# A change to a kernel

A Trainium2 kernel in raw Bass. Each change is traced through the code before it is run; then its result is given, and at the end why.

## The inputs

From the reference program:

~~~python
kernel_name = 'mk_adj_resnorm_d2_adj_r2_c3e8ef'
_drawn_inputs = setup_inputs
def setup_inputs(seed: int=0):
    np.random.seed(seed)
    _w = jnp.asarray
    def _rec_inputs():
        import jax
        import jax.numpy as jnp
        _gk = jax.random.key(seed)
        x = -0.000929 + 1 * jax.random.normal(jax.random.fold_in(_gk, 1), (8192, 128), jnp.float32)
        _a = jax.random.bernoulli(jax.random.fold_in(_gk, 2), 0.000244141, (8192, 8192))
        _a = jnp.logical_or(_a, jnp.swapaxes(_a, -1, -2))
        _a = jnp.logical_or(_a, jnp.eye(8192, dtype=bool))
        _af = _a.astype(jnp.float32)
        _af = _af * jax.random.uniform(jax.random.fold_in(_gk, 3), (8192, 8192), jnp.float32, 0.05, 1)
        adj = _af
        return (x, adj)
    x, adj = _rec_inputs()
    def _L0_gnn_setup():
        import jax, jax.numpy as jnp
        import numpy as np
        OVERFLOW_MARGIN = 1e-08
        N, D, OUT = (4096, 128, 128)
        key = jax.random.key(seed)
        k1, k2, k3 = jax.random.split(key, 3)
        values = jax.random.normal(k1, (N, D), dtype=jnp.float32)
        adjacency = jax.random.uniform(k2, (N, N), dtype=jnp.float32)
        W = jax.random.normal(k3, (D, OUT), dtype=jnp.float32) * 0.05
        b = jnp.zeros((OUT,), dtype=jnp.float32)
        return {'values': values, 'adjacency': adjacency, 'W': W, 'b': b}
    _L0_gnn_all = _L0_gnn_setup()
    _L0_gnn_in = {k: v for k, v in _L0_gnn_all.items() if k in ('W', 'b')}
    del _L0_gnn_all
    def _L1_gnn_setup():
        import jax, jax.numpy as jnp
        import numpy as np
        N = 8192
        C = 128
        F = 128
        key = jax.random.key(seed)
        k1, k2, k3, k4 = jax.random.split(key, 4)
        X = jax.random.normal(k1, (N, C), dtype=jnp.float32)
        adj = jax.random.uniform(k2, (N, N), dtype=jnp.float32)
        W = jax.random.normal(k3, (C, F), dtype=jnp.float32) * 0.05
        b = jax.random.normal(k4, (F,), dtype=jnp.float32) * 0.05
        return {'X': X, 'adj': adj, 'W': W, 'b': b}
    _L1_gnn_all = _L1_gnn_setup()
    _L1_gnn_in = {k: v for k, v in _L1_gnn_all.items() if k in ('W', 'b')}
    del _L1_gnn_all
    return {'x': x, 'adj': adj, 'L0_gnn_W': _L0_gnn_in['W'], 'L0_gnn_b': _L0_gnn_in['b'], 'L1_gnn_W': _L1_gnn_in['W'], 'L1_gnn_b': _L1_gnn_in['b']}
def setup_inputs(seed=0):
    import zlib
    import numpy as np
    out = dict(_drawn_inputs(seed))
    spreads = {'L0_gnn_b': (0.0, 0.1)}
    factors = {}
    for name, (base, spread) in spreads.items():
        noise = np.random.default_rng([zlib.crc32(name.encode()), seed]).standard_normal(out[name].shape)
        drawn = base * np.exp(spread * noise) if base else spread * noise
        out[name] = jnp.asarray(drawn.astype(out[name].dtype))
    for name, factor in factors.items():
        out[name] = (out[name] * factor).astype(out[name].dtype)
    return out
~~~

## The kernel

This version passes the check below. Parts that the changes do not touch are left out, as marked.

~~~python
from contextlib import ExitStack
import concourse.bass as bass
from concourse import mybir
P = 128
N = 8192
T = 512
Q = T // P
NB = N // T
TILE = Q * T
HALF = TILE // 2
HQ = Q // 2
NEAR = [3] * NB
FAR_PARTS = 4
OWN_SLOTS = 3
LENT1_SLOTS = 16
LENT3_SLOTS = 6
RING = 4
MORE = 2
AHEAD = {1: 0, 2: 0, 3: 1}
BANKS = 6
SCALE_LAG = 1
SPLIT_LAG = 2
TURN_EVERY, TURN1_LAG, FEATURES1_LAG = 2, 3, 1
ROWS3 = [r for k in range(NB // 2) for r in (NB - 1 - k, k)]
ALU = mybir.AluOpType
ACT = mybir.ActivationFunctionType
AX = mybir.AxisListType
F32 = mybir.dt.float32
F32R = mybir.dt.float32r
def held(j):
    return min(j, NEAR[j])
def early(i, j):
    return i + held(j) >= j
def far_width(i):
    return T * len([j for j in range(i, NB) if not early(i, j)])
def far_pieces(i, t):
    width, out = far_width(i), []
    for q in range(Q):
        first, last = max(q * width, t * TILE), min((q + 1) * width, (t + 1) * TILE)
        if first < last:
            out.append((q, t - q * width // TILE, first - t * TILE, last - t * TILE))
    return out
def row_order(i):
    left = [(1, i, j) for j in range(i)]
    wait = [(1, i, j) for j in range(i, NB) if early(i, j)]
    far = [(0, i, t) for t in range(far_width(i) // T)]
    spread = sorted([((k + 0.5) / len(left), e) for k, e in enumerate(left)] +
                    [((k + 0.5) / len(far), e) for k, e in enumerate(far)])
    return [e for _, e in spread] + wait
def up(i):
    return NB - 1 - i
class Plan:
    def __init__(self):
        self.loads = [e for i in range(NB) for e in row_order(i)]
        self.loads += [(2, i, j) for i in reversed(range(NB - 1)) for j in reversed(range(i + 1, NB))]
        self.loads += [(3, i, j) for i in ROWS3 for j in reversed(range(i + 1))]
        number = {key: n for n, key in enumerate(self.loads)}
        self.takes, self.pe_before = [], {}
        needs, order = [], []
        def take(sweep, i, j, layers, scaled=False):
            n = number[(sweep, i, j)]
            late = NB * (j + 1) + SCALE_LAG
            needs.append(max(n, min(late, NB * NB - 1) if scaled else 0, needs[-1] if needs else 0))
            order.append(max(n, late if scaled else 0, order[-1] if order else 0))
            self.takes.append((n, i, j, layers))
        def scaled_takes(i):
            for k in range(held(i) + 1):
                take(1, i - k, i, (0,), scaled=True)
        for i in range(NB):
            done = i == 0
            for j in range(i):
                if not done and (number[(1, i, j)] > i * NB + SCALE_LAG or j == i - 1):
                    scaled_takes(i - 1)
                    done = True
                take(1, i, j, (0,))
            self.pe_before.setdefault(len(self.takes), []).extend([("features0", i), ("degree", i)])
        scaled_takes(NB - 1)
        for sweep, i, j in self.loads[NB * NB:]:
            take(sweep, i, j, (0, 1) if sweep == 2 and not early(i, j) else (1,))
        self.end = len(self.takes)
        self.needs = needs
        self.group = []
        first, self.last = {}, {}
        for u, (n, i, j, layers) in enumerate(self.takes):
            of = {}
            for layer in layers:
                kind = ("early0" if early(i, j) else "late0") if layer == 0 else ("right1" if j > i else "left1")
                g = of[layer] = (kind, i)
                first.setdefault(g, u)
                self.last[g] = u
            self.group.append(of)
        self.first = first
        feature_needed = {}
        for u, (_, i, j, layers) in enumerate(self.takes):
            if 1 in layers:
                feature_needed.setdefault(j, u)
        self.late_rows = [i for i in reversed(range(NB)) if ("late0", i) in first]
        self.turn0, self.turn1, self.features1 = {}, {}, {}
        before = -TURN_EVERY
        for i in reversed(range(NB)):
            end = self.last[("late0", i) if i in self.late_rows else ("early0", i)]
            need = feature_needed[i]
            before = self.turn0[i] = min(max(end + 2, before + TURN_EVERY), need)
            self.turn1[i] = min(before + TURN1_LAG, need)
            self.features1[i] = min(self.turn1[i] + FEATURES1_LAG, need)
        self.empty = {g: u + 1 for g, u in self.last.items()}
        for i in range(NB):
            if i not in self.late_rows:
                self.empty[("early0", i)] = max(self.turn0[i] - 1, self.last[("early0", i)] + 1)
        self.turn_out = {}
        for m, i in enumerate(ROWS3):
            g = ("left1", i)
            if m >= 2:
                self.empty[g] = max(self.empty[g], self.turn_out[ROWS3[m - 2]])
            self.turn_out[i] = self.empty[g] + 1
            if m >= 1:
                self.turn_out[i] = max(self.turn_out[i], self.turn_out[ROWS3[m - 1]] + 2)
        for table, kind in ((self.turn0, "turn0"), (self.turn1, "turn1"), (self.features1, "features1")):
            for i in reversed(range(NB)):
                self.pe_before.setdefault(min(table[i], self.end), []).append((kind, i))
        for i in ROWS3:
            self.pe_before.setdefault(min(self.turn_out[i], self.end), []).append(("turn_out", i))
        self.bank, self.bank_turn = {}, {}
        ends, used = [-1] * BANKS, [0] * BANKS
# ... lines 125 to 130 left out
        lo_order = []
        for u, (n, i, j, layers) in enumerate(self.takes):
            key = (order[u] + SPLIT_LAG, 0.3)
            lo_order.append(max(key, lo_order[-1] if lo_order else key))
        self.take_of = {n: u for u, (n, _, _, _) in enumerate(self.takes)}
        last_late0 = max(self.last[g] for g in self.last if g[0] == "late0")
        self.lent_again = last_late0
        self.natives = len([u for u in self.takes if self.loads[u[0]][0] == 1])
        holds = [None] * (OWN_SLOTS + LENT1_SLOTS + LENT3_SLOTS)
        self.slot, self.held_before = [], []
        for n, (sweep, i, j) in enumerate(self.loads):
# ... lines 142 to 146 left out
            def free_at(s):
                m = holds[s]
                if m is None:
                    return -1 if s < OWN_SLOTS + LENT1_SLOTS else needs[last_late0]
                if m not in self.take_of:
                    return m
                return needs[self.take_of[m]]
# ... lines 154 to 158 left out
        self.buffer, self.half_before, where = [], [], {}
        for u, (n, _, _, _) in enumerate(self.takes):
            sweep = self.loads[n][0]
            ring = [(0, b) for b in range(RING)] + ([(sweep, b) for b in range(MORE)] if sweep == 3 else [])
            for half in range(2):
                if u < self.natives:
                    self.buffer.append(None)
                    self.half_before.append(None)
                    continue
                first_use = 2 * self.natives - 1, 2 * last_late0 + 1
                b = min(ring, key=lambda b: where.get(b, first_use[b[0] == 3]))
                self.buffer.append(b)
                self.half_before.append(where.get(b, first_use[b[0] == 3]))
                where[b] = 2 * u + half
        self.landings, seen = [], [0] * len(holds)
        self.summed, self.far_summed, total, far_total = [], [], 0, 0
        for n, (sweep, i, j) in enumerate(self.loads):
# ... lines 176 to 182 left out
        def ahead(k, sub):
            return k + AHEAD[self.loads[self.takes[k][0]][0]] if sub and k < self.end else k
        def hi_key(k, sub):
            k = ahead(k, sub)
            return (order[k], 0.25, k, sub) if k < self.end else (inf, 0, k, sub)
        def lo_key(k, sub):
            k = ahead(k, sub)
            return (*lo_order[k], k, sub) if k < self.end else (inf, 0, k, sub)
        act, dve, pool = [], [], []
        for u in range(self.natives, self.end):
            act.append((hi_key(u, 0), "high", u))
            dve.append((lo_key(u, 0), "low", u))
        for n in range(NB * NB):
            if self.loads[n][0] == 1:
                dve.append(((n, 0, 0, 0), "sum", n))
            else:
                act.append(((n, 0, 0, 0), "far", n))
        self.splits = [j for j in reversed(range(NB)) if any(not early(i, j) for i in range(j))]
        for j in self.splits:
            at = number[(2, max(i for i in range(j) if not early(i, j)), NB - 1)] - 2
            act.append(((at, 0.2, 0, 0), "split_high", j))
            dve.append(((at + SPLIT_LAG, 0.31, 0, 0), "split_low", j))
        for i in range(NB):
            row = NB * (i + 1)
            dve.append(((row - 1, 0.4, 0, 0), "fold", i))
            dve.append(((row, 0.1, 0, 0), "take_degree", i))
            act.append(((row, 0.15, 0, 0), "root", i))
            dve.append(((row + SCALE_LAG, 0.2, 0, 0), "make_scale", i))
            dve.append(((row + SCALE_LAG, 0.21, 0, 0), "features0", i))
        for g in self.last:
            k = self.empty[g]
            (act if g[0] in ("early0", "right1") else dve).append(
                ((hi_key if g[0] in ("early0", "right1") else lo_key)(k, 1), "empty_" + g[0], g[1]))
            if g[0] == "right1" or (g[0] == "early0" and g[1] in self.late_rows):
                pool.append(((k, 2, 0), "store_" + g[0], g[1]))
        for i in reversed(range(NB)):
            k0, k1, k2 = self.turn0[i], self.turn1[i], self.features1[i]
            split = min(k0 + 1, k1)
            dve.append((lo_key(k0, 3), "add_x", i))
            act.append((hi_key(split, 4), "root_x1", i))
            dve.append((lo_key(split, 5), "make_x1", i))
            act.append((hi_key(k1, 6), "x1_columns", i))
            act.append((hi_key(k2, 7), "features1_high", i))
            dve.append((lo_key(k2, 8), "features1_low", i))
            pool.append(((split, 5, 0), "store_x1", i))
            free = self.turn0[i + 2] if i + 2 < NB else self.first[("early0", NB - 1)]
            if i + 2 >= NB:
                free = self.last[("early0", NB - 1)] - 1
            pool.append(((max(k0 - 5, free), 9, up(i)), "load_x", i))
        for m, i in enumerate(ROWS3):
            k = self.turn_out[i]
            dve.append((lo_key(k, 3), "add_x1", i))
            act.append((hi_key(k + 1, 4), "root_out", i))
            dve.append((lo_key(k + 1, 5), "make_out", i))
            pool.append(((k + 1, 5, 0), "store_out", i))
            free = self.turn_out[ROWS3[m - 2]] if m >= 2 else self.features1[0]
            pool.append(((max(self.empty[("left1", i)] - 6, free), 9, m), "load_x1", i))
        self.act = [e[1:] for e in sorted(act)]
        self.dve = [e[1:] for e in sorted(dve)]
        self.pool = [e[1:] for e in sorted(pool)]
    def nth(self, engine, kinds):
        return {(kind, i): m for m, (kind, i) in enumerate(e for e in engine if e[0] in kinds)}
def gnn_kernel(
    nc: bass.Bass,
    x_rows: bass.AP,
# ... lines 248 to 257 left out
):
    plan = Plan()
    loads, takes, end = plan.loads, plan.takes, plan.end
    SLOTS = OWN_SLOTS + LENT1_SLOTS + LENT3_SLOTS
    with ExitStack() as ctx:
        def sem(name):
            return ctx.enter_context(nc.semaphore(name))
        top = [-(-nc.sbuf_base // 64) * 64]
        def at(offset, name, shape, dtype=F32):
            return nc.alloc_sbuf_tensor_at(name, shape, dtype, offset=offset)
        def take_bytes(nbytes):
            offset = top[0]
            top[0] += -(-nbytes // 64) * 64
            return offset
        def put(name, shape, dtype=F32):
            nbytes = 4
            for d in shape[1:]:
                nbytes *= d
            return at(take_bytes(nbytes), name, shape, dtype)
# ... lines 277 to 283 left out
        low_ring = {0: at(ring_at + RING * HALF * 4, "low0", [P, RING, HALF], F32R)}
        own = put("own", [P, OWN_SLOTS, TILE])
        lent1 = at(feat0_at + feats, "lent1", [P, LENT1_SLOTS, TILE])
        lent3 = at(feat0_at, "lent3", [P, LENT3_SLOTS, TILE])
# ... lines 288 to 303 left out
        x1_t = at(scratch + 24 * T, "x1_t", [P, T])
        y_t = at(scratch + 24 * T, "y_t", [P, 2, T])
        w_sb = put("w_sb", [P, P])
        b_sb = put("b_sb", [P, P])
        ident = put("ident", [P, P])
        ident_r = put("ident_r", [P, P], F32R)
        ones = put("ones", [P, 1])
        scale = put("scale", [P, NB, 2, Q])
        far_parts = put("far_parts", [P, NB, Q, FAR_PARTS])
        far = put("far", [P, Q])
        deg = put("deg", [P, 2, Q])
        root = put("root", [P, 2, Q])
        inv = put("inv", [P, 2, Q])
        margin = put("margin", [P, 2, Q])
        stats = put("stats", [P, Q, 6])
        moments = put("moments", [P, Q, 2])
        var = put("var", [P, Q])
        sdev = put("sdev", [P, Q])
        rstd = put("rstd", [P, Q])
        def raw(n):
            s = plan.slot[n]
            if s < OWN_SLOTS:
                return own[:, s, :]
            s -= OWN_SLOTS
            return lent1[:, s, :] if s < LENT1_SLOTS else lent3[:, s - LENT1_SLOTS, :]
        def high(m):
            ring, b = plan.buffer[m]
            return high_ring[ring][:, b, :]
        def low(m):
            ring, b = plan.buffer[m]
            return low_ring[ring][:, b, :]
        acc = [ctx.enter_context(nc.psum_tensor(f"acc{b}", [P, T], F32)) for b in range(BANKS)]
        turned = ctx.enter_context(nc.psum_tensor("turned", [P, T], F32))
        mixed = ctx.enter_context(nc.psum_tensor("mixed", [P, T], F32))
# ... lines 338 to 357 left out
        degree_done = sem("degree_done")
        deg_ready = sem("deg_ready")
        root_ready = sem("root_ready")
        scale_ready = sem("scale_ready")
        feat0_ready = sem("feat0_ready")
        split_ready = sem("split_ready")
        staged = sem("staged")
        sums_stored = [sem(f"sums_stored{r}") for r in range(2)]
        sums0_ready = sem("sums0_ready")
        turn0_done = sem("turn0_done")
        h_ready = sem("h_ready")
        var_ready = sem("var_ready")
        sdev_ready = sem("sdev_ready")
        x1_ready = sem("x1_ready")
        turn1_done = sem("turn1_done")
        x1_t_ready = sem("x1_t_ready")
        mixed1_done = sem("mixed1_done")
        feat1_high_ready = sem("feat1_high_ready")
        feat1_ready = sem("feat1_ready")
        x1_stored = sem("x1_stored")
        y_t_ready = sem("y_t_ready")
        turn_out_done = sem("turn_out_done")
        z_ready = sem("z_ready")
        out_ready = sem("out_ready")
        out_stored = [sem(f"out_stored{r}") for r in range(2)]
        dve_step = sem("dve_step")
        norm = plan.nth(plan.dve, ("make_x1", "make_out"))
        stage_at = plan.nth([e for e in plan.act if e[0] == "empty_right1" or
                             (e[0] == "empty_early0" and e[1] in plan.late_rows)],
                            ("empty_early0", "empty_right1"))
        third = {i: m for m, i in enumerate(ROWS3)}
        def ring_of_x(i):
            r = up(i) % 2
            loaded = sum(16 * (2 if k in plan.late_rows else 1) for k in range(i, NB) if up(k) % 2 == r)
            return r, loaded
        def ring_of_x1(i):
            r = third[i] % 2
            before = ring_of_x(0 if up(0) % 2 == r else 1)[1]
            loaded = sum(16 * (2 if k != NB - 1 else 1) for k in ROWS3[:third[i] + 1] if third[k] % 2 == r)
            return r, before + loaded
        block = ctx.enter_context(nc.Block())
        @block.sync
        def _(sp):
            sp.dma_start(w_sb[:, :], w0).then_inc(const_landed, 16)
            sp.dma_start(b_sb[:, :], b0.partition_broadcast(P)).then_inc(const_landed, 16)
            for n, (sweep, i, j) in enumerate(loads):
# ... lines 404 to 407 left out
                m = plan.held_before[n]
                if m is not None:
                    if loads[m][0] == 0:
                        sp.wait_ge(far_summed, plan.far_summed[m])
# ... lines 412 to 416 left out
                elif plan.slot[n] >= OWN_SLOTS + LENT1_SLOTS:
                    sp.wait_ge(halves_used, 2 * plan.lent_again + 2)
                source = adj_far[plan.far_summed[n] - 1] if sweep == 0 else adj_tiles[i, j]
                sp.dma_start(raw(n), source).then_inc(tile_landed[plan.slot[n]], 16)
        @block.gpsimd
        def _(pool):
            nc.gpsimd.memset(ident[:, :], 0.0).then_inc(zeroed, 1)
            pool.wait_ge(zeroed, 1)
            nc.gpsimd.affine_select(out=ident[:, :], in_=ident[:, :], compare_op=ALU.not_equal, fill=1.0,
                                    base=0, pattern=[[-1, P]], channel_multiplier=1).then_inc(ident_ready, 1)
            pool.wait_ge(ident_ready, 1)
            nc.gpsimd.tensor_copy(ident_r[:, :], ident[:, :]).then_inc(ident_ready, 1)
            def stored(layer, i):
                m = stage_at[("empty_right1" if layer else "empty_early0", i)]
                pool.wait_ge(sums_stored[m % 2], 16 * (m // 2 + 1))
            for kind, i in plan.pool:
                if kind in ("store_early0", "store_right1"):
                    m = stage_at[(kind.replace("store", "empty"), i)]
                    pool.wait_ge(staged, m + 1)
                    pool.dma_start(sums_rows[int(kind == "store_right1"), i], stage[:, m % 2, :])\
                        .then_inc(sums_stored[m % 2], 16)
                elif kind == "load_x":
                    r, _ = ring_of_x(i)
                    if i >= NB - 2:
                        pool.wait_ge(scale_ready, NB)
                        if i == NB - 1:
                            pool.dma_start(w_sb[:, :], w1).then_inc(const1_landed, 16)
                            pool.dma_start(b_sb[:, :], b1.partition_broadcast(P)).then_inc(const1_landed, 16)
                    else:
                        pool.wait_ge(h_ready, up(i) - 1)
                    pool.dma_start(x_in[:, r], x_rows[i]).then_inc(x_landed[r], 16)
                    if i in plan.late_rows:
                        stored(0, i)
                        pool.wait_ge(turn0_done, up(i) - 1)
# ... lines 451 to 475 left out
        def _(pe):
            for u in range(end + 1):
                for kind, i in plan.pe_before.get(u, []):
                    if kind == "features0":
                        if i == 0:
# ... lines 481 to 496 left out
                    elif kind == "turn0":
                        if i == NB - 1:
                            pe.wait_ge(ident_ready, 2)
                            pe.wait_ge(deg_ready, NB)
                        else:
                            pe.wait_ge(h_ready, up(i))
# ... lines 503 to 547 left out
                if u < plan.natives:
# ... lines 549 to 551 left out
                    for q in range(Q):
                        mm = nc.tensor.matmul(bank, feat0[:, j * Q + q, :], raw(n)[:, q * T:(q + 1) * T],
                                              start=(u == plan.first[g] and q == 0),
                                              stop=(u == plan.last[g] and q == Q - 1))
                        if q % HQ == HQ - 1:
                            mm.then_inc(halves_used, 1)
                    continue
                for half in range(2):
                    a_high, a_low = high(2 * u + half), low(2 * u + half)
                    pe.wait_ge(low_ready, 2 * (u - plan.natives) + half + 1)
                    if half == 1 and u == plan.last.get(("left1", i)):
                        bank = acc[plan.bank[("left1", i)]]
                        for q in range(Q):
# ... lines 565 to 568 left out
                    for layer in layers:
                        g = plan.group[u][layer]
                        for c in range(HQ):
                            q = half * HQ + c
                            chunk = slice(c * T, (c + 1) * T)
                            f_high, f_low = (f[layer][:, j * Q + q, :] for f in (feat_high, feat_low))
# ... lines 575 to 577 left out
                            mm = nc.tensor.matmul(bank, f_low, a_high[:, chunk], start=False,
                                                  stop=(u == plan.last[g] and q == Q - 1))
                    mm.then_inc(halves_used, 1)
        @block.scalar
        def _(act):
            for kind, i in plan.act:
                if kind == "high":
                    n = takes[i][0]
                    act.wait_ge(tile_landed[plan.slot[n]], 16 * plan.landings[n])
                    if i == plan.natives:
                        act.wait_ge(tile_summed, plan.summed[-1])
                        act.wait_ge(far_summed, plan.far_summed[-1])
                    for half in range(2):
                        m = 2 * i + half
                        act.wait_ge(halves_used, plan.half_before[m] + 1)
                        nc.scalar.copy(high(m), raw(n)[:, half * HALF:(half + 1) * HALF])\
                            .then_inc(high_ready, 1)
                elif kind == "far":
# ... lines 596 to 598 left out
                    _, r, t = loads[i]
                    for q, k, first, past in far_pieces(r, t):
                        piece = raw(i)[:, first:past]
                        ins = nc.scalar.activation(piece, piece, ACT.Copy, accum_out=far_parts[:, r, q, k:k + 1])
                    ins.then_inc(far_summed, 1)
                elif kind == "split_high":
                    if i == plan.splits[0]:
                        act.wait_ge(halves_used, 2 * plan.natives)
                        act.wait_ge(tile_summed, plan.summed[-1])
                        act.wait_ge(far_summed, plan.far_summed[-1])
                    nc.scalar.copy(feat_high[0][:, i * Q:(i + 1) * Q, :], feat0[:, i * Q:(i + 1) * Q, :])\
                        .then_inc(split_high_ready, 1)
                elif kind == "root":
                    act.wait_ge(deg_ready, i + 1)
                    nc.scalar.activation(root[:, :, :], deg[:, :, :], ACT.Sqrt).then_inc(root_ready, 1)
                elif kind in ("empty_early0", "empty_right1"):
                    g = (kind[6:], i)
                    b = plan.bank[g]
                    act.wait_ge(halves_used, 2 * plan.last[g] + 2)
                    if (kind, i) in stage_at:
                        m = stage_at[(kind, i)]
                        if m >= 2:
                            act.wait_ge(sums_stored[m % 2], 16 * (m // 2))
                        nc.scalar.copy(stage[:, m % 2, :], acc[b][:, :]).then_inc(bank_emptied[b], 1)
                        act.wait_ge(bank_emptied[b], plan.bank_turn[g] + 1)
                        act.sem_inc(staged, 1)
                    else:
                        if i >= NB - 2:
                            act.wait_ge(scale_ready, NB)
                        else:
                            act.wait_ge(turn0_done, up(i) - 1)
                        nc.scalar.copy(sums_in[:, up(i) % 2, :], acc[b][:, :]).then_inc(bank_emptied[b], 1)
                        act.wait_ge(bank_emptied[b], plan.bank_turn[g] + 1)
                        act.sem_inc(sums0_ready, 1)
                elif kind in ("root_x1", "root_out"):
                    act.wait_ge(var_ready, norm[(kind.replace("root", "make"), i)] + 1)
                    nc.scalar.activation(sdev[:, :], var[:, :], ACT.Sqrt).then_inc(sdev_ready, 1)
                elif kind == "x1_columns":
                    act.wait_ge(turn1_done, up(i) + 1)
                    nc.scalar.copy(x1_t[:, :], mixed[:, :]).then_inc(x1_t_ready, 1)
                elif kind == "features1_high":
                    act.wait_ge(mixed1_done, up(i) + 1)
                    for q in range(Q):
                        ins = nc.scalar.activation(feat_high[1][:, i * Q + q, :], mixed_q[:, q, :], ACT.Copy,
                                                   scale=scale[:, i, 1, q:q + 1])
                    ins.then_inc(feat1_high_ready, 1)
        @block.vector
        def _(dve):
            taken = [0]
            def then(ins):
                taken[0] += 1
                ins.then_inc(dve_step, 1)
                dve.wait_ge(dve_step, taken[0])
            nc.vector.memset(margin[:, 1, :], 0.0)
            nc.vector.memset(margin[:, 0, :], 1e-8)
            nc.vector.memset(far_parts[:, :, :, :], 0.0)
            nc.vector.memset(ones[:, :], 1.0).then_inc(consts_ready, 1)
            dve.wait_ge(consts_ready, 1)
            def heron(dst, square, guess):
                then(nc.vector.tensor_scalar(guess, guess, 1e-30, None, ALU.max))
                then(nc.vector.reciprocal(dst, guess))
                then(nc.vector.tensor_tensor(dst, dst, square, ALU.mult))
                then(nc.vector.tensor_tensor(dst, dst, guess, ALU.add))
            def moments_of_h():
                for q in range(Q):
                    ins = nc.vector.bn_stats(stats[:, q, :], h[:, q, :])
                then(ins)
                for q in range(Q):
                    ins = nc.vector.bn_aggr(moments[:, q, :], stats[:, q, :])
                then(ins)
                nc.vector.tensor_scalar(var[:, :], moments[:, :, 1], 1e-5, None, ALU.add).then_inc(var_ready, 1)
            def normalise(m, dst, done):
                dve.wait_ge(sdev_ready, m + 1)
                heron(rstd[:, :], var[:, :], sdev[:, :])
                then(nc.vector.tensor_scalar(rstd[:, :], rstd[:, :], 0.5, None, ALU.mult))
                then(nc.vector.reciprocal(rstd[:, :], rstd[:, :]))
                for q in range(Q):
                    ins = nc.vector.tensor_scalar(dst[:, q, :], h[:, q, :], moments[:, q, 0:1], rstd[:, q:q + 1],
                                                  ALU.subtract, ALU.mult)
                ins.then_inc(done, 1)
            in_row = 0
            for kind, i in plan.dve:
                if kind == "low":
                    n = takes[i][0]
                    for half in range(2):
                        m = 2 * i + half
                        dve.wait_ge(high_ready, m - 2 * plan.natives + 1)
                        nc.vector.tensor_tensor(low(m), raw(n)[:, half * HALF:(half + 1) * HALF],
                                                high(m).bitcast(F32), ALU.subtract).then_inc(low_ready, 1)
                elif kind == "sum":
# ... lines 689 to 693 left out
                    else:
                        dve.wait_ge(tile_summed, plan.summed[i] - 1)
                        ins = nc.vector.tensor_tensor(run[:, :], run[:, :], raw(i), ALU.add)
                    ins.then_inc(tile_summed, 1)
                    in_row += 1
                elif kind == "fold":
                    in_row = 0
                    dve.wait_ge(tile_summed, plan.summed[NB * (i + 1) - 1])
                    then(nc.vector.tensor_tensor(run[:, :HALF], run[:, :HALF], run[:, HALF:], ALU.add))
                    if i > 0:
                        dve.wait_ge(degree_done, i)
                    nc.vector.tensor_tensor(rowsum[:, :], run[:, :T], run[:, T:HALF], ALU.add).then_inc(row_folded, 1)
                elif kind == "take_degree":
                    dve.wait_ge(degree_done, i + 1)
                    if i > 0:
                        dve.wait_ge(root_ready, i)
                        dve.wait_ge(scale_ready, i)
                    dve.wait_ge(far_summed, plan.far_summed[NB * (i + 1) - 1])
                    then(nc.vector.tensor_reduce(far[:, :], far_parts[:, i, :, :], AX.X, ALU.add))
                    nc.vector.tensor_tensor(deg[:, 0, :], turned[:, 0:Q], far[:, :], ALU.add)
                    nc.vector.scalar_tensor_tensor(out=deg[:, 1, :], in0=turned[:, 0:Q], scalar=1.0, in1=far[:, :],
                                                   op0=ALU.add, op1=ALU.add).then_inc(deg_ready, 1)
                elif kind == "make_scale":
                    dve.wait_ge(mixed0_done, i + 1)
                    if i > 0:
                        dve.wait_ge(feat0_ready, i)
                    for q in range(Q):
                        ins = nc.vector.tensor_tensor(biased[:, q, :], mixed_q[:, q, :], b_sb[:, :], ALU.add)
                    ins.then_inc(mixed0_used, 1)
                    dve.wait_ge(root_ready, i + 1)
                    heron(inv[:, :, :], deg[:, :, :], root[:, :, :])
                    then(nc.vector.scalar_tensor_tensor(out=inv[:, :, :], in0=inv[:, :, :], scalar=0.5,
                                                        in1=margin[:, :, :], op0=ALU.mult, op1=ALU.add))
                    nc.vector.reciprocal(scale[:, i, :, :], inv[:, :, :]).then_inc(scale_ready, 1)
                elif kind == "features0":
                    dve.wait_ge(scale_ready, i + 1)
                    for q in range(Q):
                        ins = nc.vector.tensor_scalar(feat0[:, i * Q + q, :], biased[:, q, :],
                                                      scale[:, i, 0, q:q + 1], None, ALU.mult)
                    ins.then_inc(feat0_ready, 1)
                elif kind == "split_low":
                    k = plan.splits.index(i)
                    dve.wait_ge(split_high_ready, k + 1)
                    rows = slice(i * Q, (i + 1) * Q)
                    nc.vector.tensor_tensor(feat_low[0][:, rows, :], feat0[:, rows, :],
                                            feat_high[0][:, rows, :].bitcast(F32), ALU.subtract).then_inc(split_ready, 1)
                elif kind == "empty_late0":
                    g = ("late0", i)
                    b, (r, loaded) = plan.bank[g], ring_of_x(i)
                    dve.wait_ge(halves_used, 2 * plan.last[g] + 2)
                    dve.wait_ge(x_landed[r], loaded)
                    nc.vector.tensor_tensor(sums_in[:, r, :], sums_in[:, r, :], acc[b][:, :], ALU.add)\
                        .then_inc(bank_emptied[b], 1)
                    dve.wait_ge(bank_emptied[b], plan.bank_turn[g] + 1)
                    dve.sem_inc(sums0_ready, 1)
                elif kind == "add_x":
# ... lines 750 to 754 left out
                    for q in range(Q):
                        ins = nc.vector.scalar_tensor_tensor(
                            out=h[:, q, :], in0=turned_q[:, q, :], scalar=scale[:, i, 0, q:q + 1],
                            in1=x_in[:, r, q, :], op0=ALU.mult, op1=ALU.add)
                    ins.then_inc(h_ready, 1)
                    dve.wait_ge(h_ready, up(i) + 1)
                    moments_of_h()
                elif kind == "make_x1":
                    if i < NB - 1:
                        dve.wait_ge(turn1_done, up(i))
                        dve.wait_ge(x1_stored, 16 * up(i))
                    normalise(norm[(kind, i)], x1, x1_ready)
                elif kind == "features1_low":
                    dve.wait_ge(feat1_high_ready, up(i) + 1)
                    for q in range(Q):
                        ins = nc.vector.scalar_tensor_tensor(
                            out=feat_low[1][:, i * Q + q, :], in0=mixed_q[:, q, :], scalar=scale[:, i, 1, q:q + 1],
                            in1=feat_high[1][:, i * Q + q, :].bitcast(F32), op0=ALU.mult, op1=ALU.subtract)
                    ins.then_inc(feat1_ready, 1)
                elif kind == "empty_left1":
                    g = ("left1", i)
                    b, m, (r, loaded) = plan.bank[g], third[i], ring_of_x1(i)
                    dve.wait_ge(halves_used, 2 * plan.last[g] + 2)
                    if m >= 2:
                        dve.wait_ge(turn_out_done, m - 1)
                    if i == NB - 1:
                        ins = nc.vector.tensor_copy(y_t[:, r, :], acc[b][:, :])
                    else:
                        dve.wait_ge(x_landed[r], loaded)
                        ins = nc.vector.tensor_tensor(y_t[:, r, :], acc[b][:, :], sums_in[:, r, :], ALU.add)
                    ins.then_inc(bank_emptied[b], 1)
                    dve.wait_ge(bank_emptied[b], plan.bank_turn[g] + 1)
                    dve.sem_inc(y_t_ready, 1)
                elif kind == "add_x1":
# ... lines 789 to 802 left out
                    nc.vector.scalar_tensor_tensor(out=h[:, :, :], in0=z[:, :, :], scalar=0.0,
                                                   in1=x_in[:, r], op0=ALU.max, op1=ALU.add).then_inc(z_ready, 1)
                    dve.wait_ge(z_ready, 2 * m + 2)
                    moments_of_h()
                elif kind == "make_out":
# ... lines 808 to 810 left out
                    else:
                        for r in range(2):
                            dve.wait_ge(sums_stored[r], 16 * len([k for k in stage_at.values() if k % 2 == r]))
                    normalise(norm[(kind, i)], o[:, m % 2], out_ready)
def kernel(x, adj, L0_gnn_W, L0_gnn_b, L1_gnn_W, L1_gnn_b):
# ... lines 816 to 832 left out
    args = [nc.dram_tensor(name, a.shape, F32, kind="ExternalInput").ap() for name, a in arrays.items()]
    args.append(nc.dram_tensor("out_rows", (NB, P, Q, P), F32, kind="ExternalOutput").ap())
    args.append(nc.dram_tensor("x1_rows", (NB, P, Q, P), F32, kind="Internal").ap())
    args.append(nc.dram_tensor("sums_rows", (2, NB, P, T), F32, kind="Internal").ap())
# ... lines 837 to 841 left out
~~~

## The check

Each version is built for the chip and then run in the instruction-level simulator with its race detector on. The run must end, and the outputs must be finite and agree with the reference within bounds. A version can fail by a data race, a semaphore race, a deadlock, NaN or inf, wrong values, a read of memory that it has not written, or a refusal by the build. The simulator fills memory that was never written with NaN and refuses most reads of bytes that still belong to an earlier tile.

## Change 1, to the kernel above

~~~diff
--- before.py
+++ after.py
@@ -55,7 +55,7 @@
         self.loads += [(2, i, j) for i in reversed(range(NB - 1)) for j in reversed(range(i + 1, NB))]
         self.loads += [(3, i, j) for i in ROWS3 for j in reversed(range(i + 1))]
         number = {key: n for n, key in enumerate(self.loads)}
-        self.takes, self.pe_before = [], {}
+        self.takes, self.pe_before, self.degree_at = [], {}, []
         needs, order = [], []
         def take(sweep, i, j, layers, scaled=False):
             n = number[(sweep, i, j)]
@@ -74,6 +74,7 @@
                     done = True
                 take(1, i, j, (0,))
             self.pe_before.setdefault(len(self.takes), []).extend([("features0", i), ("degree", i)])
+            self.degree_at.append(len(self.takes))
         scaled_takes(NB - 1)
         for sweep, i, j in self.loads[NB * NB:]:
             take(sweep, i, j, (0, 1) if sweep == 2 and not early(i, j) else (1,))
@@ -206,7 +207,7 @@
             row = NB * (i + 1)
             dve.append(((row - 1, 0.4, 0, 0), "fold", i))
             dve.append(((row, 0.1, 0, 0), "take_degree", i))
-            act.append(((row, 0.15, 0, 0), "root", i))
+            pool.append(((self.degree_at[i], 0, 0), "root", i))
             dve.append(((row + SCALE_LAG, 0.2, 0, 0), "make_scale", i))
             dve.append(((row + SCALE_LAG, 0.21, 0, 0), "features0", i))
         for g in self.last:
@@ -219,7 +220,7 @@
             k0, k1, k2 = self.turn0[i], self.turn1[i], self.features1[i]
             split = min(k0 + 1, k1)
             dve.append((lo_key(k0, 3), "add_x", i))
-            act.append((hi_key(split, 4), "root_x1", i))
+            pool.append(((split, 4, 0), "rstd_x1", i))
             dve.append((lo_key(split, 5), "make_x1", i))
             act.append((hi_key(k1, 6), "x1_columns", i))
             act.append((hi_key(k2, 7), "features1_high", i))
@@ -232,7 +233,7 @@
         for m, i in enumerate(ROWS3):
             k = self.turn_out[i]
             dve.append((lo_key(k, 3), "add_x1", i))
-            act.append((hi_key(k + 1, 4), "root_out", i))
+            pool.append(((k + 1, 4, 0), "rstd_out", i))
             dve.append((lo_key(k + 1, 5), "make_out", i))
             pool.append(((k + 1, 5, 0), "store_out", i))
             free = self.turn_out[ROWS3[m - 2]] if m >= 2 else self.features1[0]
@@ -313,12 +314,13 @@
         far = put("far", [P, Q])
         deg = put("deg", [P, 2, Q])
         root = put("root", [P, 2, Q])
+        half = put("half", [P, 2, Q])
+        minus_half = put("minus_half", [P, Q])
         inv = put("inv", [P, 2, Q])
         margin = put("margin", [P, 2, Q])
         stats = put("stats", [P, Q, 6])
         moments = put("moments", [P, Q, 2])
         var = put("var", [P, Q])
-        sdev = put("sdev", [P, Q])
         rstd = put("rstd", [P, Q])
         def raw(n):
             s = plan.slot[n]
@@ -367,7 +369,8 @@
         turn0_done = sem("turn0_done")
         h_ready = sem("h_ready")
         var_ready = sem("var_ready")
-        sdev_ready = sem("sdev_ready")
+        rstd_ready = sem("rstd_ready")
+        powers_ready = sem("powers_ready")
         x1_ready = sem("x1_ready")
         turn1_done = sem("turn1_done")
         x1_t_ready = sem("x1_t_ready")
@@ -426,6 +429,9 @@
                                     base=0, pattern=[[-1, P]], channel_multiplier=1).then_inc(ident_ready, 1)
             pool.wait_ge(ident_ready, 1)
             nc.gpsimd.tensor_copy(ident_r[:, :], ident[:, :]).then_inc(ident_ready, 1)
+            nc.gpsimd.memset(half[:, :, :], 0.5).then_inc(powers_ready, 1)
+            nc.gpsimd.memset(minus_half[:, :], -0.5).then_inc(powers_ready, 1)
+            pool.wait_ge(powers_ready, 2)
             def stored(layer, i):
                 m = stage_at[("empty_right1" if layer else "empty_early0", i)]
                 pool.wait_ge(sums_stored[m % 2], 16 * (m // 2 + 1))
@@ -435,6 +441,12 @@
                     pool.wait_ge(staged, m + 1)
                     pool.dma_start(sums_rows[int(kind == "store_right1"), i], stage[:, m % 2, :])\
                         .then_inc(sums_stored[m % 2], 16)
+                elif kind == "root":
+                    pool.wait_ge(deg_ready, i + 1)
+                    nc.gpsimd.tensor_tensor(root[:, :, :], deg[:, :, :], half[:, :, :], ALU.pow).then_inc(root_ready, 1)
+                elif kind in ("rstd_x1", "rstd_out"):
+                    pool.wait_ge(var_ready, norm[(kind.replace("rstd", "make"), i)] + 1)
+                    nc.gpsimd.tensor_tensor(rstd[:, :], var[:, :], minus_half[:, :], ALU.pow).then_inc(rstd_ready, 1)
                 elif kind == "load_x":
                     r, _ = ring_of_x(i)
                     if i >= NB - 2:
@@ -608,9 +620,6 @@
                         act.wait_ge(far_summed, plan.far_summed[-1])
                     nc.scalar.copy(feat_high[0][:, i * Q:(i + 1) * Q, :], feat0[:, i * Q:(i + 1) * Q, :])\
                         .then_inc(split_high_ready, 1)
-                elif kind == "root":
-                    act.wait_ge(deg_ready, i + 1)
-                    nc.scalar.activation(root[:, :, :], deg[:, :, :], ACT.Sqrt).then_inc(root_ready, 1)
                 elif kind in ("empty_early0", "empty_right1"):
                     g = (kind[6:], i)
                     b = plan.bank[g]
@@ -630,9 +639,6 @@
                         nc.scalar.copy(sums_in[:, up(i) % 2, :], acc[b][:, :]).then_inc(bank_emptied[b], 1)
                         act.wait_ge(bank_emptied[b], plan.bank_turn[g] + 1)
                         act.sem_inc(sums0_ready, 1)
-                elif kind in ("root_x1", "root_out"):
-                    act.wait_ge(var_ready, norm[(kind.replace("root", "make"), i)] + 1)
-                    nc.scalar.activation(sdev[:, :], var[:, :], ACT.Sqrt).then_inc(sdev_ready, 1)
                 elif kind == "x1_columns":
                     act.wait_ge(turn1_done, up(i) + 1)
                     nc.scalar.copy(x1_t[:, :], mixed[:, :]).then_inc(x1_t_ready, 1)
@@ -654,11 +660,6 @@
             nc.vector.memset(far_parts[:, :, :, :], 0.0)
             nc.vector.memset(ones[:, :], 1.0).then_inc(consts_ready, 1)
             dve.wait_ge(consts_ready, 1)
-            def heron(dst, square, guess):
-                then(nc.vector.tensor_scalar(guess, guess, 1e-30, None, ALU.max))
-                then(nc.vector.reciprocal(dst, guess))
-                then(nc.vector.tensor_tensor(dst, dst, square, ALU.mult))
-                then(nc.vector.tensor_tensor(dst, dst, guess, ALU.add))
             def moments_of_h():
                 for q in range(Q):
                     ins = nc.vector.bn_stats(stats[:, q, :], h[:, q, :])
@@ -668,10 +669,7 @@
                 then(ins)
                 nc.vector.tensor_scalar(var[:, :], moments[:, :, 1], 1e-5, None, ALU.add).then_inc(var_ready, 1)
             def normalise(m, dst, done):
-                dve.wait_ge(sdev_ready, m + 1)
-                heron(rstd[:, :], var[:, :], sdev[:, :])
-                then(nc.vector.tensor_scalar(rstd[:, :], rstd[:, :], 0.5, None, ALU.mult))
-                then(nc.vector.reciprocal(rstd[:, :], rstd[:, :]))
+                dve.wait_ge(rstd_ready, m + 1)
                 for q in range(Q):
                     ins = nc.vector.tensor_scalar(dst[:, q, :], h[:, q, :], moments[:, q, 0:1], rstd[:, q:q + 1],
                                                   ALU.subtract, ALU.mult)
@@ -721,9 +719,7 @@
                         ins = nc.vector.tensor_tensor(biased[:, q, :], mixed_q[:, q, :], b_sb[:, :], ALU.add)
                     ins.then_inc(mixed0_used, 1)
                     dve.wait_ge(root_ready, i + 1)
-                    heron(inv[:, :, :], deg[:, :, :], root[:, :, :])
-                    then(nc.vector.scalar_tensor_tensor(out=inv[:, :, :], in0=inv[:, :, :], scalar=0.5,
-                                                        in1=margin[:, :, :], op0=ALU.mult, op1=ALU.add))
+                    then(nc.vector.tensor_tensor(inv[:, :, :], root[:, :, :], margin[:, :, :], ALU.add))
                     nc.vector.reciprocal(scale[:, i, :, :], inv[:, :, :]).then_inc(scale_ready, 1)
                 elif kind == "features0":
                     dve.wait_ge(scale_ready, i + 1)
~~~

### Trace

1. The diff, hunk by hunk.
 - Plan: a new list `degree_at`, one entry per row, appended after the `("features0", i), ("degree", i)` entry of `pe_before`.
 - `root` moves from the ACT list to the pool list with key `(degree_at[i], 0, 0)`.
 - `root_x1` becomes `rstd_x1` on pool with key `(split, 4, 0)`; `root_out` becomes `rstd_out` on pool with key `(k + 1, 4, 0)`.
 - Buffers: `half` [P,2,Q] and `minus_half` [P,Q] are added, `sdev` is removed.
 - Semaphores: `sdev_ready` is replaced by `rstd_ready`, and `powers_ready` is added.
 - Pool code: two memsets, a wait, and two `tensor_tensor(..., ALU.pow)` branches.
 - ACT code: both Sqrt branches are removed.
 - DVE code: `heron` is removed, `normalise` waits on `rstd_ready`, and `make_scale` adds `margin` to `root`.

2. Space. `half` takes 2*4*4 = 32 bytes, padded to 64; `minus_half` takes 16, padded to 64; `sdev` gave back 64. Net growth is 64 bytes per partition. The total depends on left-out lines and cannot be formed here, and the growth is small.

3. Name shadowing. Is `half` rebound before the pool block uses it? The tensor `half` belongs to `gnn_kernel`. `for half in range(2)` occurs in the PE, ACT and DVE functions, each a nested `def _`, so each loop makes a local there. The pool function has no printed `for half`, so it reads the tensor. In `Plan`, `for half in range(2)` sits in another scope. Lines 451 to 475 of the pool block are partly left out; they hold the rest of the stores and loads. The printed use is sound.

4. Operands. `nc.gpsimd.tensor_tensor(root, deg, half, ALU.pow)`: all three are SBUF F32 [P,2,Q], so the rule of the Trainium skill's "GPSIMD Engine Reference" that this engine has no PSUM access is met. `rstd`, `var`, `minus_half` are all [P,Q] in SBUF. Does GpSimd accept pow as a two-tensor op? The Trainium skill does not say. The passing code has no pow, so this point remains a build risk.

5. Initialisation. `memset(half, 0.5)` and `memset(minus_half, -0.5)` each increment `powers_ready` by 1, and `pool.wait_ge(powers_ready, 2)` precedes the loop over `plan.pool`. Both reads come after it on the same engine. The only value waited for is the sum, so which memset finishes first does not matter. Closed.

6. Pool order and key types. Pool keys are triples, as `(k, 2, 0)` and `(split, 5, 0)`. The new keys have the same length. Ties compare the kind string and then `i`, both comparable. `degree_at[i]` is `len(self.takes)`, on the same scale as `k`, `turn0` and `self.empty`, which are take indices.

7. Values of `degree_at`. For `i` = 0, no takes exist, so 0. For `i` = 1, scaled_takes(0) adds one take (held(0) = 0) and (1,1,0) adds at most one, so 2. For `i` = 15 the list includes rows below 15 whole and their scaled takes, but not scaled_takes(15), which adds held(15)+1 = 4 takes. Hence `degree_at[15]` = `natives` - 4. With held = 0,1,2,3,3,..., the total of scaled takes is 1+2+3+13*4 = 58, and left takes total 120, so natives = 178 and `degree_at[15]` = 174.

8. Does any pool entry that needs a later root sort before it? `load_x` of 15 waits `scale_ready >= NB`, that is 16, which needs every root. Its key is `max(turn0[15] - 5, last[("early0", 15)] - 1)`. `early0` row 15 gets its last take in scaled_takes(15), k = 0 comes first: (1,15,15), then 14, 13, 12. So the take for i = 15 is at u = 174. Left takes (1,15,j) precede it. So `last[("early0", 15)]` = 174 and `free` = 173. `turn0[15]`: end is 174 (row 15 has no far part), so `max(176, before + 2)`, where `before` = -2 gives 176, subject to `need`, the first layer-1 take of column 15, which is a sweep 2 take at or beyond 178. `turn0[15]` = 176, `k0 - 5` = 171. The key is `(173, 9, 0)`.

9. The root for row 15 has key `(174, 0, 0)`. Since 173 < 174, `load_x` for 15 sorts ahead of `root` 15 in `plan.pool`. Is the wait in `load_x` satisfied without that root? `load_x` runs `if i >= NB - 2: pool.wait_ge(scale_ready, NB)`. `scale_ready` is incremented once per `make_scale`, by `nc.vector.reciprocal(scale[:, i, :, :], ...)`, and that follows `dve.wait_ge(root_ready, i + 1)`. For `i` = 15 it needs `root_ready` = 16, which only pool's `root` 15 can give.

10. Check of step 8's counts. Is the first take of scaled_takes(15) really the one with row 15? `for k in range(held(i) + 1): take(1, i - k, i, ...)`, with i = 15: k = 0 gives (1,15,15), then (1,14,15), (1,13,15), (1,12,15). The group kind for layer 0 uses `early(i, j)`; row 15, column 15: 15 + 3 >= 15, early. So u = len(takes) at that call = `degree_at[15]`, because the append happens right before `scaled_takes(NB - 1)`. No earlier take of row 15 counts as later. So `last[("early0", 15)] = degree_at[15]` whatever the exact totals are.

11. Does `load_x` use another key? `free = self.turn0[i + 2] if i + 2 < NB else ...`; for i = 15, 17 < 16 is false, then `if i + 2 >= NB: free = self.last[("early0", NB - 1)] - 1`, giving `degree_at[15] - 1`. The first term is `k0 - 5`: `turn0[15] = min(max(end + 2, 0), need)`, at most end + 2, so `k0 - 5` is at most `degree_at[15] - 3`. Is 15 in `late_rows`? A late group needs j with 15 + held(j) < j, impossible for j <= 15. The maximum is `degree_at[15] - 1`, strictly below. For i = 14, `i + 2 >= NB` holds too, so `load_x` 14 has the same `free`.

12. What pool meets. It issues in program order: `root` 0 to 14 (keys at most the take index before row 15), then `load_x` 15, which waits for `scale_ready` 16. At that point `scale_ready` reaches 15. DVE stands in `make_scale` 15 at `root_ready >= 16`. Pool cannot go on to `root` 15 since it stands behind the wait. In the old code the root was on ACT, so this cycle did not exist. Nothing printed adds to `root_ready` elsewhere.

13. Remaining places. `rstd_x1` at `(split, 4, 0)` precedes `store_x1` at `(split, 5, 0)`; `rstd_out` precedes `store_out` likewise. DVE waits `rstd_ready >= m + 1` with m from `norm` in DVE order. `var` is rewritten by `moments_of_h` only after `normalise` waited for the prior pow. `root` is rewritten after `deg_ready`, which follows `scale_ready >= i`, so its reader is done. In `make_scale`, the value sqrt(deg) + margin matches the old Heron value. No fault that comes earlier.

14. Weighing. The cycle pool `load_x` 15 → `scale_ready` 16 → DVE `make_scale` 15 → `root_ready` 16 → pool `root` 15 is fixed by the printed sort keys and holds on every schedule. A refusal of pow on GpSimd at build would come before it, but nothing printed supports that refusal. The forecast is a deadlock.

Verdict before the run: it deadlocks (chance of passing: 4 in 100).

### Result

The version deadlocked.

~~~text
DeadlockException: Deadlock detected!
simulate(): machine quiescent with 11 timeline(s) still parked — deadlock:
  Core 0: DVE waits for PL, PL waits for DVE.
  Core 0: DVE is stuck at I-11086 (TensorTensor, kernel.py:722): root_ready (Sem151) is 15 and must be >= 16. PL I-1367 (TensorTensor, kernel.py:446) would add 1, but comes 4 instructions after I-1361, where PL is stuck.
  Core 0: PL is stuck at I-1361 (DMACopy, kernel.py:455): scale_ready (Sem152) is 15 and must be >= 16. DVE I-11088 (Reciprocal, kernel.py:723) would add 1, but comes 1 instruction after I-11086, where DVE is stuck.
  Core 0: SP is stuck at I-787 (DMACopy, kernel.py:423): halves_used (Sem142) is 348 and must be >= 354. PE I-2949 (Matmult, kernel.py:565) would add 1, but comes 2 instructions after I-2947, where PE is stuck; 519 more instructions would add to it.
  Core 0: ACT is stuck at I-8607 (EventSemaphore, just before kernel.py:639): halves_used (Sem142) is 348 and must be >= 350. PE I-2949 (Matmult, kernel.py:565) would add 1, but comes 
~~~

## Trying a fix

Steps 9 and 12 found it: PL's `load_x` 15 awaits `scale_ready` 16 (it is 15), DVE awaits `root_ready` 16 (it is 15), and PL's `root` 15 sorts behind `load_x`. The change's `root` key must come earlier; subtracting one suffices. SP, ACT merely follow; the message is cut.

~~~diff
--- before.py
+++ after.py
@@ -208,5 +208,5 @@
             dve.append(((row - 1, 0.4, 0, 0), "fold", i))
             dve.append(((row, 0.1, 0, 0), "take_degree", i))
-            pool.append(((self.degree_at[i], 0, 0), "root", i))
+            pool.append(((self.degree_at[i] - 1, 0, 0), "root", i))
             dve.append(((row + SCALE_LAG, 0.2, 0, 0), "make_scale", i))
             dve.append(((row + SCALE_LAG, 0.21, 0, 0), "features0", i))
~~~

`root` 15 gets (173, 0, 0), ahead of `load_x` 15 at (173, 9, 0) and `load_x` 14 at (173, 9, 1). Stores of early sums, which the PE may need before a row's degree, have keys at least three below `degree_at`, so they still precede it. The `rstd` entries sort before the loads that depend on them. No space or count changes. The left-out pool waits and the accuracy of `pow` remain as risks; passing is likely. Chance of passing: 87 in 100.

The patched version passed the check.

The run confirms that a `root` key one lower lets row 15's pow precede both loads; the patched version was not run on a chip. It cures the fault and gives up nothing of the change, since `load_x` 15 awaits that root anyway. The cause's "must come earlier" is too strong: raising the key of `load_x` for `i >= NB - 2` past that of `root` 15 is another place.

## Why change 1 failed

The rule is the code's: an engine cannot pass its own unmet wait, so work that a wait needs, even through a second engine, has to stand ahead of that wait in its queue. Before the change the roots were on ACT, whose queue does not stop at Pool's wait. A chip would hang too, since the Trainium skill's "Debugging Trainium Hangs" names an unsatisfiable set of semaphore waits as a cause (not run).

The trace in hindsight. Steps 8 to 12 decided it and hold.

The counts of step 7 agree with the message: 348 for `halves_used` is 2 * 174. Step 4 left open whether GpSimd takes pow with two tensors; the build and simulator accepted it in the patched version, which settles nothing about the chip. Step 2 could not form the space total because of left-out lines; the build took it. Step 3 calls lines 451 to 475 partly left out, but all of them are left out; the patched version passed with them.

To carry over. When work that feeds a semaphore moves onto another engine's sorted queue, compare its sort key with that of every wait already there that depends on it, directly or through other engines, see that nothing its own wait needs stands behind it, and do so for the last row as well.
